# A change to a kernel

A Trainium2 kernel in Tile for eight cores. Each change is traced through the code before it is run; then its result is given, and at the end why.

## The inputs

From the reference program:

~~~python
kernel_name = 'mk_early_fusion_d1_tok_img2048_r4_7557e0'
~~~

The reference program's inputs, by name, type and shape, before any split over the cores:

~~~text
x: bfloat16 [64, 64, 64, 2]
txt: bfloat16 [64, 77, 512]
L0_tok_A: bfloat16 [64, 64, 64, 2]
L0_tok_B: bfloat16 [64, 64, 2]
L0_tok_log_dt: bfloat16 [64, 1]
L0_attn_w_qkv: bfloat16 [768, 512]
L0_attn_b_qkv: bfloat16 [768]
L0_attn_w_out: bfloat16 [512, 512]
L0_attn_b_out: bfloat16 [512]
L0_ffn_weight: bfloat16 [512, 512]
L0_ffn_bias: bfloat16 [512]
~~~

## The kernel

This version passes the check below. Lines that stand in the diff are not repeated here, as marked.

~~~python
from concourse import mybir
from concourse.masks import make_identity
from concourse.kernels.custom_comms.mesh import tile_mesh_alltoall_device
F32 = mybir.dt.float32
BF16 = mybir.dt.bfloat16
ALU = mybir.AluOpType
ACTF = mybir.ActivationFunctionType
AX = mybir.AxisListType
NC = 8
HL = 8
NB = 8
D = 512
ST = 64
SX = 77
S = ST + SX
NTXT = NB * SX
TXT_TILES = [(0, 128), (128, 128), (256, 128), (384, 128), (512, 104)]
GROUPS = [list(range(NC))]
def input_shard_spec():
    c = ("core_a", "core_b", "hbm")
    return {
        "x": (None, c, None, None),
        "txt": (c, None, None),
        "L0_tok_A": (c, None, None, None),
        "L0_tok_B": (c, None, None),
        "L0_tok_log_dt": (c, None),
    }
def kernel(tc, ins, outs):
    nc = tc.nc
    out = outs[0][:, :, :]
    ins = {k: v[tuple([slice(None)] * len(v.shape))] for k, v in ins.items()}
    V, A, G, PE, SY = nc.vector, nc.scalar, nc.gpsimd, nc.tensor, nc.sync
    from contextlib import ExitStack
    with ExitStack() as ctx:
        ctx.enter_context(nc.allow_non_contiguous_dma(reason="small strided loads"))
        ctx.enter_context(nc.allow_low_precision(reason="bf16 operands of fp32 accumulations"))
        cst = ctx.enter_context(tc.sbuf_pool(name="cst", bufs=1))
        wk = ctx.enter_context(tc.sbuf_pool(name="wk", bufs=2))
        big = ctx.enter_context(tc.sbuf_pool(name="big", bufs=1))
# ... lines 40 to 51 stand in the diff
        A.dma_start(out=Craw[:], in_=ins["x"])
        txt = []
        tflat = ins["txt"].rearrange("b t d -> (b t) d")
        for k, (o, n) in enumerate(TXT_TILES):
            t = big.tile([128, D], BF16, name=f"txt{k}")
            SY.dma_start(out=t[:n], in_=tflat[o:o + n])
            txt.append(t)
        wq = tk.tile([128, 6, D], BF16, name="wq")
        A.dma_start(out=wq[:], in_=ins["L0_attn_w_qkv"].rearrange("(m p) d -> p m d", p=128))
        wf = tk.tile([128, 4, D], BF16, name="wf")
        SY.dma_start(out=wf[:], in_=ins["L0_ffn_weight"].rearrange("(m p) d -> p m d", p=128))
        wo = tk.tile([128, 4, D], BF16, name="wo")
        SY.dma_start(out=wo[:], in_=ins["L0_attn_w_out"].rearrange("(m p) d -> p m d", p=128))
        bq = cst.tile([128, 6], BF16, name="bq")
        bsrc = ins["L0_attn_b_qkv"]
        for j in range(4):
            for pr in range(2):
                SY.dma_start(out=bq[32 * j:32 * j + 32, pr:4:2],
                             in_=bsrc[0:512].rearrange("(h j p r) -> j p r h", h=2, j=4, p=2)[j, pr])
        SY.dma_start(out=bq[:, 4:6], in_=bsrc[512:768].rearrange("(m p) -> p m", p=128))
        bvx = cst.tile([128, 2, 2], BF16, name="bvx")
        for j in range(4):
            for par in range(2):
                r0 = 32 * j + 16 * par
                SY.dma_start(out=bvx[r0:r0 + 16, :, 0], in_=bsrc[640:768].rearrange("(h j d) -> j d h", h=2, d=16)[j])
# ... lines 77 to 107 stand in the diff
            def mmq(ps, pairs, start):
                n = len(pairs)
                for q in range(4):
# ... lines 111 to 121 stand in the diff
            PE.transpose(bps[:], Bre[:].rearrange("h c n -> h (c n)"), idb[:HL, :HL])
            Bv = tk.tile([128, HL], BF16, name="Bv")
            V.tensor_copy(Bv[:], bps[:])
            Cre = tk.tile([64, HL, 2, ST], BF16, name="Cre")
            G.tensor_copy(Cre[:, :, 0, :], Craw[:, :, :, 0])
            G.tensor_scalar(Cre[:, :, 1, :], Craw[:, :, :, 1], -1.0, None, op0=ALU.mult)
            CT = tk.tile([128, HL, NC, 4, NB], BF16, name="CT")
            cps = mm.tile([128, HL, 64], BF16, name="cps", tag="mm")
            for h in range(HL):
                PE.transpose(cps[:, h, :], Cre[:, h, :, :].rearrange("p c n -> p (c n)"), idb[:64, :64])
            A.copy(CT[:, :, :, 0, :].rearrange("p h r c -> p (h r) c"),
                   cps[:].rearrange("p h (r c) -> p (h r) c", c=NB))
            def square(src, srcT, nm):
                Hb = tk.tile([128, HL, 128], BF16, name=f"{nm}b")
                HTb = tk.tile([128, HL, 128], BF16, name=f"{nm}Tb")
                for k in range(2):
                    h0 = 4 * k
                    p1 = tp.tile([128, 4, 128], F32, name="hp", tag="th", bufs=2)
                    mmq(p1, [(lambda q: srcT[:, h0 + q, :], lambda q: src[:, h0 + q, :])], True)
                    V.tensor_copy(Hb[:, h0:h0 + 4, :], p1[:])
                    p2 = tp.tile([128, 4, 128], F32, name="hp", tag="th", bufs=2)
                    mmq(p2, [(lambda q: src[:, h0 + q, :], lambda q: srcT[:, h0 + q, :])], True)
                    A.copy(HTb[:, h0:h0 + 4, :], p2[:])
                return Hb, HTb
            def times(Fb, FTb, Hb, HTb):
                for k in range(2):
                    h0 = 4 * k
                    mmq(Wp[k], [(lambda q: FTb[:, h0 + q, :], lambda q: Hb[:, h0 + q, :]),
                                (lambda q: idb[:], lambda q: Hb[:, h0 + q, :])], False)
# ... lines 151 to 156 stand in the diff
            FTb = tk.tile([128, HL, 128], BF16, name="FTb")
            for k in range(2):
                V.tensor_copy(Fb[:, 4 * k:4 * k + 4, :], Wp[k][:])
# ... lines 160 to 179 stand in the diff
                    V.tensor_tensor(x0[:], xp[:], Bv[:], op=ALU.add)
# ... lines 181 to 213 stand in the diff
        wsum = cst.tile([128, 1], F32, name="wsum")
        V.tensor_reduce(wsum[:], wf[:].rearrange("p m d -> p (m d)"), axis=AX.X, op=ALU.add, apply_absolute_value=True)
        ones32 = cst.tile([128, 128], F32, name="ones32")
        V.memset(ones32[:], 1.0)
        sps = mm.tile([128, 1], F32, name="sps", tag="mm")
        PE.matmul(sps[:], ones32[:], wsum[:], start=True, stop=True)
        scale = cst.tile([128, 1], F32, name="scale")
        V.tensor_scalar(scale[:], sps[:], 1.0 / (D * D), None, op0=ALU.mult)
        thr = cst.tile([128, 2], F32, name="thr")
        V.tensor_scalar(thr[:, 0:1], scale[:], 1e-10, 0.5, op0=ALU.add, op1=ALU.mult)
        V.tensor_scalar(thr[:, 1:2], scale[:], 1e-10, -0.5, op0=ALU.add, op1=ALU.mult)
# ... lines 225 to 232 stand in the diff
                          wo[:].rearrange("p m (h j q r) -> p (m h) q j r", h=2, j=4, q=2)[:, :, pr])
        wqT = big.tile([128, 4, 768], BF16, name="wqT")
        woT = big.tile([128, 4, D], BF16, name="woT")
        wfT = big.tile([128, 4, D], BF16, name="wfT")
        flip = 0
        wopv = wop[:].rearrange("p m h q j r -> p m (h q j r)")
        for (src, dst, nm) in ((wq, wqT, 6), (wopv, woT, 4), (wt, wfT, 4)):
            for m in range(nm):
                ps = mm.tile([128, 4, 128], BF16, name="wps", tag="mm")
                for kc in range(4):
                    PE.transpose(ps[:, kc, :], src[:, m, kc * 128:(kc + 1) * 128], idb[:])
                cp = (V.tensor_copy if flip else A.copy)
                if nm == 6 and m < 4:
                    for gg in range(2):
                        g = 2 * m + gg
                        d4 = dst[:, :, 0:512].rearrange("p k (h q j r) -> p k h q j r", h=2, q=2, j=4)[:, :, g // 4, :, g % 4]
                        cp(d4, ps[:, :, gg * 64:gg * 64 + 64].rearrange("p k (q r) -> p k q r", q=2))
                else:
                    cp(dst[:, :, m * 128:(m + 1) * 128], ps[:])
                flip ^= 1
        bqf = cst.tile([128, 6], F32, name="bqf")
        V.tensor_copy(bqf[:], bq[:])
        bop = mm.tile([1, D], F32, name="bop", tag="mm")
        for c in range(4):
            PE.matmul(bop[:], bvx[:, c // 2, 0:1], woT[:, c, :], start=c == 0, stop=c == 3)
        borow = cst.tile([1, D], BF16, name="borow")
        V.tensor_tensor(borow[:], bop[:], brow[:, 0, :], op=ALU.add)
        Sk = cst.tile([128, 8, 2, 16], BF16, name="Sk")
        G.tensor_copy(Sk[:], idb[:].rearrange("p (g d) -> p g d", d=16).unsqueeze(2).to_broadcast([128, 8, 2, 16]))
        pmask = cst.tile([128, 2], F32, name="pmask")
        V.tensor_reduce(pmask[:], id32[:].rearrange("p (j r d) -> p r j d", r=2, d=16), axis=AX.XY, op=ALU.add)
        rmask = cst.tile([128, 4, 2], F32, name="rmask")
        V.tensor_reduce(rmask[:], id32[:].rearrange("p (q r t) -> p q r t", r=2, t=16)[:, :, :, 0:13], axis=AX.X, op=ALU.add)
        DS = cst.tile([128, 2, 128], BF16, name="DS")
        DSr = cst.tile([128, 4, 128], BF16, name="DSr")
        G.memset(DS[:], 0.0)
        G.memset(DSr[:], 0.0)
        for bb in range(2):
            for par in range(2):
                for rep in range(2):
# ... lines 273 to 279 stand in the diff
        def layernorm_T(src, n, eng, ps, dst_tag="xn"):
            st = wk.tile([128, 6], F32, name="st", tag="st", bufs=4)
# ... lines 282 to 291 stand in the diff
                PE.transpose(ps[:, kc, :n], xn[:n, kc * 128:(kc + 1) * 128], idb[:n, :n])
            return ps
# ... lines 294 to 300 stand in the diff
        kb_x = tk.tile([128, NTXT], BF16, name="kb_x")
        kzt = big.tile([128, 2, NB, 2, ST], BF16, name="kzt")
        kzx = big.tile([128, 2, NB, 2, 64], BF16, name="kzx")
        kzr = big.tile([128, 2, NB, 2, 16], BF16, name="kzr")
        G.memset(kzr[:], 0.0)
        Vt = big.tile([128, NB, 8, 2, 16], BF16, name="Vt")
        Vx = big.tile([128, NB, 8, 2, 16], BF16, name="Vx")
# ... lines 308 to 327 stand in the diff
                    A.activation(kz_out(c, b0, nbt, 0), pv[:, :, 0:64], ACTF.Copy, scale=pmask[:, 0:1])
                    V.tensor_scalar(kz_out(c, b0, nbt, 1), pv[:, :, 0:64], pmask[:, 1:2], None, op0=ALU.mult)
# ... lines 330 to 335 stand in the diff
                for kc in range(4):
                    for r in range(2):
                        PE.matmul(ps[64 * r:64 * r + 64, b].rearrange("p g d -> p (g d)"), lhs(kc, b0 + b), wqT[:, kc, 640:768],
                                  start=kc == 0 and b == 0, stop=kc == 3, skip_group_check=True)
            for par in range(2):
                r = slice(par * 64, par * 64 + 64)
                (A.copy if par else V.tensor_copy)(Vout[r, b0:b0 + 4, :, par, :].rearrange("p b g d -> p (b g) d"),
# ... lines 343 to 349 stand in the diff
        G.memset(xTr[:], 0.0)
        for r in range(2):
            G.tensor_copy(xTr[:, :, :, r, 0:13], xTx[:, :, 0:NTXT].rearrange("p k (b t) -> p k b t", t=SX)[:, :, :, 64:77])
        for s in range(2):
            ps = mm.tile([128, 8, 16], F32, name="vrp", tag="mm")
            for bqi in range(4):
                b = 4 * s + bqi
                for kc in range(4):
                    PE.matmul(ps[32 * bqi:32 * bqi + 32].rearrange("p g d -> p (g d)"),
                              xTr[:, kc, b].rearrange("p r t -> p (r t)"),
                              wqT[:, kc, 640:768], start=kc == 0, stop=kc == 3)
            vrs = wk.tile([128, 8, 16], BF16, name="vrs", tag="vrs", bufs=2)
            A.copy(vrs[:], ps[:])
# ... lines 363 to 397 stand in the diff
                PE.matmul(o, kz[r, c // 2, b].rearrange("p r t -> p (r t)"), qT[r, c, b, :], start=i == 0, stop=True, skip_group_check=True)
            return f
        def rem_region(s, c):
            def f(j, o, i):
                r = slice(32 * j, 32 * j + 32)
                for bqi in range(4):
                    b = 4 * s + bqi
                    PE.matmul(o[32 * bqi:32 * bqi + 32], kzr[r, c // 2, b].rearrange("p r t -> p (r t)"), qT[r, c, b, :],
                              start=i == 0, stop=True, skip_group_check=True)
            return f
        sends = []
        def post(t, m, is_tok):
            if is_tok:
                n = 128
                cols = lambda c: aT[:, c, 2 * m:2 * m + 2].rearrange("p b s -> p (b s)")
            else:
                o, n = TXT_TILES[m]
                cols = lambda c: aTx[:, c, o:o + n]
            ps = mm.tile([128, D], F32, name="ops", tag="mm")
            PE.matmul(ps[:n], ones1[:, :n], borow[:], start=True, stop=False, skip_group_check=True)
            if is_tok:
                for i in range(4):
                    PE.matmul(ps[:, i * 128:(i + 1) * 128], rec2[:, i, 2 * m:2 * m + 2].rearrange("p c r h -> p (c r h)"), idb[:],
                              start=False, stop=False, skip_group_check=True)
            else:
# ... lines 423 to 429 stand in the diff
            for c in range(4):
                PE.matmul(ps[:n], yT[:, c, :n], wfT[:, c, :], start=False, stop=c == 3, skip_group_check=True)
            o_t = wk.tile([128, D], BF16, name="o_t", tag="o_t", bufs=9)
            A.copy(o_t[:n], ps[:n])
            ev = every[t]
            with tc.collective(replica_groups=GROUPS, shared_outs=[ev[:]], sems=1) as cc:
                (rs,) = cc.sems
                inc = cc.remote_dma_broadcast_einops(ev[:n], o_t[:n], remote_sem=rs, repeat="R p f -> S p R f")
                cc.wait_inc(rs, inc, acquire=[ev[:]])
            if is_tok:
                for c2 in range(2):
                    dst = out.rearrange("(r b) s d -> b s r d", r=NC)[2 * m + c2, 0:ST]
                    SY.dma_start(out=dst, in_=ev[64 * c2:64 * c2 + 64])
            else:
                f = o
                while f < o + n:
                    b = f // SX
                    e = min(o + n, (b + 1) * SX)
                    dst = out.rearrange("(r b) s d -> b s r d", r=NC)[b, ST + f - b * SX:ST + e - b * SX]
                    SY.dma_start(out=dst, in_=ev[f - o:e - o])
                    f = e
        aTx = big.tile([128, 4, NTXT], BF16, name="aTx")
        plan = {1: [(True, 0), (False, 0)], 3: [(True, 1), (False, 1)], 4: [(False, 2)], 5: [(True, 2)], 6: [(False, 3)], 7: [(True, 3), (False, 4)]}
        slot = 0
# ... lines 454 to 473 stand in the diff
                for bb, b in enumerate((2 * bp, 2 * bp + 1)):
                    s, bqi = b // 4, b % 4
                    for j in range(4):
                        w = DS[:, bb, 32 * j:32 * j + 32]
                        for tl in range(2):
                            PE.matmul(o, w, exs[bb][:, tl * 4 + c, j, :], start=first, stop=False, skip_group_check=True)
                            first = False
                        PE.matmul(o, DSr[:, bqi, 32 * j:32 * j + 32], exr[:, s, c, j, :], start=False,
                                  stop=bb == 1 and j == 3, skip_group_check=True)
            rcp = wk.tile([128, S], BF16, name="rcp", tag="rcp", bufs=2)
            V.reciprocal(rcp[:], den[:])
            for bb, b in enumerate((2 * bp, 2 * bp + 1)):
# ... lines 486 to 492 stand in the diff
                            o = num[32 * j:32 * j + 32, c2, :]
                            g = 4 * (c // 2) + j
                            for tl, Vb in enumerate((Vt, Vx)):
                                PE.matmul(o, Vb[:, b, g].rearrange("p r d -> p (r d)"), exs[bb][:, tl * 4 + c, j, :],
                                          start=tl == 0, stop=False, skip_group_check=True)
# ... lines 498 to 505 stand in the diff
                                  start=True, stop=True, skip_group_check=True)
                    V.tensor_tensor(aT[:, 2 * cp:2 * cp + 2, b, :], rb[:, :, 0:ST], nb_[:, :, 0:ST], op=ALU.mult)
                    V.tensor_tensor(aTx[:, 2 * cp:2 * cp + 2, b * SX:(b + 1) * SX], rb[:, :, ST:S], nb_[:, :, ST:S], op=ALU.mult)
                for (is_tok, m) in plan.get(b, []):
                    post(slot, m, is_tok)
                    slot += 1
~~~

## The check

Each version is built for the chip and then run in the instruction-level simulator with its race detector on. The run must end, and the outputs must be finite and agree with the reference within bounds. A version can fail by a data race, a semaphore race, a deadlock, NaN or inf, wrong values, a read of memory that it has not written, or a refusal by the build. The simulator fills memory that was never written with NaN and refuses most reads of bytes that still belong to an earlier tile. Tile gives a tile its slot at its first write; tiles of one tag take their slots in the order in which the code first writes them, while other ready work may be reordered; a deadlock over slots is found when the kernel is built.

## Change 1, to the kernel above

~~~diff
--- before.py
+++ after.py
@@ -40,12 +40,12 @@
         mm = ctx.enter_context(tc.psum_pool(name="mm", bufs=2))
         early = ExitStack()
         tk = early.enter_context(tc.sbuf_pool(name="tk", bufs=1))
+        ldt = cst.tile([128, HL], BF16, name="ldt")
+        SY.dma_start(out=ldt[:], in_=ins["L0_tok_log_dt"].rearrange("h o -> o h").broadcast_to([128, HL]))
         Araw = tk.tile([128, HL, ST, 2], BF16, name="Araw")
         a_src = ins["L0_tok_A"].rearrange("h i j c -> i h j c")
         SY.dma_start(out=Araw[0:64], in_=a_src)
         A.dma_start(out=Araw[64:128], in_=a_src)
-        ldt = cst.tile([128, HL], BF16, name="ldt")
-        SY.dma_start(out=ldt[:], in_=ins["L0_tok_log_dt"].rearrange("h o -> o h").broadcast_to([128, HL]))
         Braw = tk.tile([HL, ST, 2], BF16, name="Braw")
         SY.dma_start(out=Braw[:], in_=ins["L0_tok_B"])
         Craw = tk.tile([64, HL, ST, 2], BF16, name="Craw")
@@ -77,31 +77,33 @@
         brow = cst.tile([1, 2, D], BF16, name="brow")
         SY.dma_start(out=brow[:, 0, :], in_=ins["L0_attn_b_out"].unsqueeze(0))
         SY.dma_start(out=brow[:, 1, :], in_=ins["L0_ffn_bias"].unsqueeze(0))
+        idb = cst.tile([128, 128], BF16, name="idb")
+        make_identity(nc, idb[:])
         id32 = cst.tile([128, 128], F32, name="id32")
         make_identity(nc, id32[:])
-        idb = cst.tile([128, 128], BF16, name="idb")
-        make_identity(nc, idb[:])
-        nhalf = cst.tile([128, 1], F32, name="nhalf")
-        V.memset(nhalf[:], -0.5)
-        eps = cst.tile([128, 1], F32, name="eps")
-        V.memset(eps[:], 1e-5)
+        warm = cst.tile([128, 1], F32, name="warm")
+        V.memset(warm[:], 0.0)
+        A.activation(warm[:], warm[:], ACTF.Exp)
         ones1 = cst.tile([1, 128], BF16, name="ones1")
         V.memset(ones1[:], 1.0)
         with tc.psum_pool(name="tokp", bufs=1) as tp:
             dt = cst.tile([128, HL], F32, name="dt")
             A.activation(dt[:], ldt[:], ACTF.Exp)
-            sg = cst.tile([128, 2, HL], F32, name="sg")
-            V.tensor_scalar(sg[:, 0, :], dt[:], 0.5, None, op0=ALU.mult)
-            V.tensor_scalar(sg[:, 1, :], dt[:], -0.5, None, op0=ALU.mult)
-            Gf = tk.tile([128, HL, 128], F32, name="Gf")
-            def bc(k, lo, hi):
-                return sg[lo:hi, k, :].unsqueeze(2).to_broadcast([hi - lo, HL, 64])
-            V.tensor_tensor(Gf[0:64, :, 0:64], Araw[0:64, :, :, 0], bc(0, 0, 64), op=ALU.mult)
-            G.tensor_tensor(Gf[0:64, :, 64:128], Araw[0:64, :, :, 1], bc(1, 0, 64), op=ALU.mult)
-            V.tensor_tensor(Gf[64:128, :, 0:64], Araw[64:128, :, :, 1], bc(0, 64, 128), op=ALU.mult)
-            G.tensor_tensor(Gf[64:128, :, 64:128], Araw[64:128, :, :, 0], bc(0, 64, 128), op=ALU.mult)
+            sgf = cst.tile([128, HL], F32, name="sgf")
+            V.tensor_scalar(sgf[:], dt[:], 0.5, None, op0=ALU.mult)
+            shl = cst.tile([128, 2, HL], BF16, name="shl")
+            V.tensor_copy(shl[:, 0, :], sgf[:])
+            V.tensor_tensor(shl[:, 1, :], sgf[:], shl[:, 0, :], op=ALU.subtract)
+            sI = [tk.tile([128, HL, 128], BF16, name=f"sI{k}") for k in range(2)]
+            for k, e in ((0, V), (1, G)):
+                e.tensor_tensor(sI[k][:], idb[:].unsqueeze(1).to_broadcast([128, HL, 128]),
+                                shl[:, k, :].unsqueeze(2).to_broadcast([128, HL, 128]), op=ALU.mult)
+            Ab = tk.tile([128, HL, 128], BF16, name="Ab")
+            V.tensor_copy(Ab[0:64, :, 0:64], Araw[0:64, :, :, 0])
+            A.mul(Ab[0:64, :, 64:128], Araw[0:64, :, :, 1], -1.0)
+            V.tensor_copy(Ab[64:128, :, 0:64], Araw[64:128, :, :, 1])
+            A.copy(Ab[64:128, :, 64:128], Araw[64:128, :, :, 0])
             Gb = tk.tile([128, HL, 128], BF16, name="Gb")
-            V.tensor_copy(Gb[:], Gf[:])
             GTb = tk.tile([128, HL, 128], BF16, name="GTb")
             Wp = [tp.tile([128, 4, 128], F32, name=f"Wp{k}") for k in range(2)]
             WTp = [tp.tile([128, 4, 128], F32, name=f"WTp{k}") for k in range(2)]
@@ -111,11 +113,14 @@
                     for j, (l, r) in enumerate(pairs):
                         PE.matmul(ps[:, q, :], l(q), r(q), start=(start and q == 0 and j == 0),
                                   stop=(j == n - 1), skip_group_check=True)
+            def scaled(k, part):
+                h0 = 4 * k
+                mmq(WTp[k], [(lambda q: Ab[:, h0 + q, :], lambda q: sI[part][:, h0 + q, :])], part == 0)
+                mmq(Wp[k], [(lambda q: sI[part][:, h0 + q, :], lambda q: Ab[:, h0 + q, :])], part == 0)
             for k in range(2):
-                h0 = 4 * k
-                mmq(WTp[k], [(lambda q: Gf[:, h0 + q, :], lambda q: id32[:])], True)
-                A.copy(GTb[:, h0:h0 + 4, :], WTp[k][:])
-                mmq(Wp[k], [(lambda q: id32[:], lambda q: Gf[:, h0 + q, :])], True)
+                scaled(k, 0)
+                A.copy(GTb[:, 4 * k:4 * k + 4, :], WTp[k][:])
+                V.tensor_copy(Gb[:, 4 * k:4 * k + 4, :], Wp[k][:])
             Bre = tk.tile([HL, 2, ST], BF16, name="Bre")
             V.tensor_copy(Bre[:], Braw[:].rearrange("h n c -> h c n"))
             bps = mm.tile([128, HL], BF16, name="bps", tag="mm")
@@ -151,6 +156,8 @@
                     mmq(WTp[k], [(lambda q: Fb[:, h0 + q, :], lambda q: HTb[:, h0 + q, :]),
                                  (lambda q: idb[:], lambda q: HTb[:, h0 + q, :])], False)
             H1, H1T = square(Gb, GTb, "H1")
+            for k in range(2):
+                scaled(k, 1)
             times(Gb, GTb, H1, H1T)
             H2, H2T = square(H1, H1T, "H2")
             Fb = tk.tile([128, HL, 128], BF16, name="Fb")
@@ -160,20 +167,29 @@
                 A.copy(FTb[:, 4 * k:4 * k + 4, :], WTp[k][:])
             times(Fb, FTb, H2, H2T)
             Xb = tk.tile([128, HL, 128], BF16, name="Xb")
-            for j in range(9):
-                last = j == 8
+            kS = tk.tile([128, NC, 4, NB, HL], BF16, name="kS")
+            def kblock(i):
+                kp = tp.tile([128, HL, NC, NB], F32, name="kp", tag="th", bufs=2)
+                for h in range(HL):
+                    PE.matmul(kp[:, h], Xb[:, h, :], CT[:, h, :, i, :], start=h == 0, stop=True, skip_group_check=True)
+                if i == 3:
+                    V.tensor_copy(kS[:, 0:4, i].rearrange("p r c h -> p h r c"), kp[:, :, 0:4])
+                    A.copy(kS[:, 4:8, i].rearrange("p r c h -> p h r c"), kp[:, :, 4:8])
+                else:
+                    (A.copy)(kS[:, :, i].rearrange("p r c h -> p h r c"), kp[:])
+            for j in range(8):
                 Wb = tk.tile([128, HL, 128], BF16, name="Wb", tag="Wb", bufs=2)
                 WTs = tk.tile([128, HL, 128], BF16, name="WTs", tag="WTs", bufs=2)
                 for k in range(2):
                     h0 = 4 * k
                     V.tensor_copy(Wb[:, h0:h0 + 4, :], Wp[k][:])
-                    if not last:
+                    if j < 7:
                         A.mul(WTs[:, h0:h0 + 4, :], WTp[k][:], float(2 ** j))
                         mmq(Wp[k], [(lambda q: WTs[:, h0 + q, :], lambda q: Wb[:, h0 + q, :])], False)
-                        if j < 7:
+                        if j < 6:
                             mmq(WTp[k], [(lambda q: Wb[:, h0 + q, :], lambda q: WTs[:, h0 + q, :])], False)
                 if j == 0:
-                    xp = mm.tile([128, HL], F32, name="xp0", tag="mm")
+                    xp = tp.tile([128, HL], F32, name="xp0", tag="th", bufs=2)
                     for h in range(HL):
                         PE.matmul(xp[:, h:h + 1], WTs[:, h, :], Bv[:, h:h + 1], start=h == 0, stop=True, skip_group_check=True)
                     x0 = tk.tile([128, HL], F32, name="x0")
@@ -181,33 +197,20 @@
                     V.tensor_tensor(Xb[:, :, 0], x0[:], dt[:], op=ALU.mult)
                 if j < 7:
                     L = 2 ** j
-                    xp = mm.tile([128, HL, L], F32, name="xp", tag="mm")
+                    xp = tp.tile([128, HL, L], F32, name="xp", tag="th", bufs=2)
                     for h in range(HL):
                         PE.matmul(xp[:, h, :], WTs[:, h, :], Xb[:, h, 0:L], start=h == 0, stop=True, skip_group_check=True)
                     V.scalar_tensor_tensor(Xb[:, :, L:2 * L], xp[:], 2.0, Xb[:, :, 0:L], op0=ALU.mult, op1=ALU.add)
-                elif j == 7:
-                    xp = mm.tile([128, HL, NC, NB], F32, name="cp", tag="mm")
-                    for h in range(HL):
-                        PE.matmul(xp[:, h], Wb[:, h, :], CT[:, h, :, 0, :], start=h == 0, stop=True, skip_group_check=True)
-                    V.scalar_tensor_tensor(CT[:, :, :, 1, :].rearrange("p h r c -> p (h r) c"),
-                                           xp[:].rearrange("p h r c -> p (h r) c"), 256.0,
-                                           CT[:, :, :, 0, :].rearrange("p h r c -> p (h r) c"), op0=ALU.mult, op1=ALU.add)
                 else:
-                    for k in range(2):
-                        xp = mm.tile([128, 4, NC, 2 * NB], F32, name="cp2", tag="mm")
-                        for q in range(4):
-                            PE.matmul(xp[:, q], Wb[:, 4 * k + q, :], CT[:, 4 * k + q, :, 0:2, :], start=q == 0, stop=True, skip_group_check=True)
-                        ct = CT[:, 4 * k:4 * k + 4].rearrange("p h r i c -> p (h r) (i c)")
-                        V.scalar_tensor_tensor(ct[:, :, 16:32], xp[:].rearrange("p h r c -> p (h r) c"), 512.0,
-                                               ct[:, :, 0:16], op0=ALU.mult, op1=ALU.add)
-            kS = tk.tile([128, NC, 4, NB, HL], BF16, name="kS")
-            kSf = kS[:].rearrange("p r i c h -> p h (r i c)")
-            for hp in range(4):
-                kp = tp.tile([128, 2, 256], F32, name="kp", tag="th", bufs=2)
-                for q in range(2):
-                    h = 2 * hp + q
-                    PE.matmul(kp[:, q, :], Xb[:, h, :], CT[:, h].rearrange("p r i c -> p (r i c)"), start=q == 0, stop=True, skip_group_check=True)
-                (V.tensor_copy if hp % 2 == 0 else A.copy)(kSf[:, 2 * hp:2 * hp + 2, :], kp[:])
+                    kblock(0)
+                    for i in range(3):
+                        for k in range(2):
+                            xp = tp.tile([128, 4, NC, NB], F32, name="cp", tag="th", bufs=2)
+                            for q in range(4):
+                                PE.matmul(xp[:, q], Wb[:, 4 * k + q, :], CT[:, 4 * k + q, :, i, :], start=q == 0, stop=True, skip_group_check=True)
+                            V.scalar_tensor_tensor(CT[:, 4 * k:4 * k + 4, :, i + 1, :], xp[:], 256.0,
+                                                   CT[:, 4 * k:4 * k + 4, :, i, :], op0=ALU.mult, op1=ALU.add)
+                        kblock(i + 1)
         recv = tk.tile([128, NC, 4, NB, HL], BF16, name="recv")
         tile_mesh_alltoall_device(tc, recv[:].rearrange("p r i c h -> p r (i c h)"),
                                   kS[:].rearrange("p r i c h -> p r (i c h)"), replica_groups=GROUPS)
@@ -225,8 +228,8 @@
         wneg = tk.tile([128, 4, D], BF16, name="wneg")
         V.tensor_scalar(wneg[:], wf[:], thr[:, 1:2], None, op0=ALU.is_lt)
         wt = tk.tile([128, 4, D], BF16, name="wt")
-        V.scalar_tensor_tensor(wt[:].rearrange("p m d -> p (m d)"), wf[:].rearrange("p m d -> p (m d)"), thr[:, 0:1],
-                               wneg[:].rearrange("p m d -> p (m d)"), op0=ALU.is_gt, op1=ALU.subtract)
+        V.tensor_scalar(wt[:], wf[:], thr[:, 0:1], None, op0=ALU.is_gt)
+        G.tensor_tensor(wt[:], wt[:], wneg[:], op=ALU.subtract)
         wop = tk.tile([128, 4, 2, 2, 4, 32], BF16, name="wop")
         for pr in range(2):
             G.tensor_copy(wop[:, :, :, pr].rearrange("p m h j r -> p (m h) j r"),
@@ -273,7 +276,7 @@
                     o = bb * 16 + rep * 8 + par
                     G.memset(DS[par * 64:par * 64 + 64, bb, o:o + 103:34], 1.0)
                     for q in (bb, bb + 2):
-                        V.tensor_copy(DSr[:, q, o:o + 103:34], rmask[:, q, par:par + 1].to_broadcast([128, 4]))
+                        G.tensor_copy(DSr[:, q, o:o + 103:34], rmask[:, q, par:par + 1].to_broadcast([128, 4]))
         Bsel = cst.tile([128, 4, 2, 8, 16], BF16, name="Bsel")
         for bb in range(2):
             G.tensor_copy(Bsel[:, :, bb], idb[:].rearrange("p (c b e m) -> p c b e m", b=2, e=2, m=8)[:, :, bb, 0].unsqueeze(3).to_broadcast([128, 4, 8, 16]))
@@ -282,10 +285,8 @@
             V.bn_stats(st[:n], src)
             mv = wk.tile([128, 2], F32, name="mv", tag="mv", bufs=4)
             V.bn_aggr(mv[:n], st[:n])
-            ve = wk.tile([128, 1], F32, name="ve", tag="ve", bufs=4)
-            V.tensor_scalar(ve[:n], mv[:n, 1:2], 1e-5, None, op0=ALU.add)
             rs = wk.tile([128, 1], F32, name="rs", tag="rs", bufs=4)
-            G.tensor_tensor(rs[:n], ve[:n], nhalf[:n], op=ALU.pow)
+            G.tensor_scalar(rs[:n], mv[:n, 1:2], 1e-5, -0.5, op0=ALU.add, op1=ALU.pow)
             xn = wk.tile([128, D], BF16, name="xn", tag="xn", bufs=3)
             eng.tensor_scalar(xn[:n], src, mv[:n, 0:1], rs[:n], op0=ALU.subtract, op1=ALU.mult)
             for kc in range(4):
@@ -294,7 +295,7 @@
         xTx = tk.tile([128, 4, NTXT + 8], BF16, name="xTx")
         G.memset(xTx[:, :, NTXT:], 0.0)
         for k, (o, n) in enumerate(TXT_TILES):
-            ps = layernorm_T(txt[k][:n], n, G, mm.tile([128, 4, 128], BF16, name="lnps", tag="mm"))
+            ps = layernorm_T(txt[k][:n], n, V, mm.tile([128, 4, 128], BF16, name="lnps", tag="mm"))
             (V.tensor_copy if k % 2 else A.copy)(xTx[:, :, o:o + n], ps[:, :, :n])
         qT = big.tile([128, 4, NB, S], BF16, name="qT")
         kb_t = tk.tile([128, NB * ST], BF16, name="kb_t")
@@ -308,20 +309,20 @@
         Vr = big.tile([128, NB, 8, 2, 16], BF16, name="Vr")
         G.memset(Vt[:], 0.0)
         G.memset(Vx[:], 0.0)
-        def qkv(xT, segs, q_out, kb, kz_out):
+        def qkv(xT, segs, q_out, kb, kz_out, bank):
             for (o, n, b0, nbt) in segs:
                 for c in range(4):
-                    ps = mm.tile([128, 512], F32, name="qps", tag="mm")
+                    ps = bank("qps")
                     for kc in range(4):
                         PE.matmul(ps[:, :n], wqT[:, kc, c * 128:(c + 1) * 128], xT(kc, o, n), start=kc == 0, stop=kc == 3)
                     t = n // nbt
                     V.tensor_scalar(q_out(c, b0, nbt), ps[:, :n].rearrange("p (b t) -> p b t", t=t), bqf[:, c:c + 1], None, op0=ALU.add)
-                ps = mm.tile([128, 512], F32, name="kps", tag="mm")
+                ps = bank("kps")
                 for kc in range(4):
                     PE.matmul(ps[:, :n], wqT[:, kc, 512:640], xT(kc, o, n), start=kc == 0, stop=kc == 3)
                 V.tensor_scalar(kb[:, o:o + n], ps[:, :n], bqf[:, 4:5], None, op0=ALU.add)
                 for c in range(2):
-                    ps = mm.tile([128, 512], F32, name="kxp", tag="mm")
+                    ps = bank("kxp")
                     PE.matmul(ps[:, :n], Sk[:, 4 * c:4 * c + 4].rearrange("p g r d -> p (g r d)"), kb[:, o:o + n], start=True, stop=True)
                     t = n // nbt
                     pv = ps[:, :n].rearrange("p (b t) -> p b t", t=t)
@@ -330,6 +331,14 @@
                     if t > 64:
                         for par in range(2):
                             V.tensor_scalar(kzr[:, c, b0:b0 + nbt, par, 0:13], pv[:, :, 64:77], pmask[:, par:par + 1], None, op0=ALU.mult)
+        def mm_bank(nm):
+            return mm.tile([128, 512], F32, name=nm, tag="mm")
+        banks = [0]
+        def any_bank(nm):
+            banks[0] += 1
+            if banks[0] % 3 == 0:
+                return mm_bank(nm)
+            return pp.tile([128, 512], F32, name=nm, tag="sc", bufs=3)
         def vproj(lhs, Vout, b0):
             ps = mm.tile([128, 4, 8, 16], F32, name="vps", tag="mm")
             for b in range(4):
@@ -343,7 +352,7 @@
                                                    ps[r].rearrange("p b g d -> p (b g) d"))
         qkv(lambda kc, o, n: xTx[:, kc, o:o + n], [(0, 308, 0, 4), (308, 308, 4, 4)],
             lambda c, b0, n: qT[:, c, b0:b0 + n, ST:S], kb_x,
-            lambda c, b0, n, par: kzx[:, c, b0:b0 + n, par, :])
+            lambda c, b0, n, par: kzx[:, c, b0:b0 + n, par, :], mm_bank)
         for b0 in (0, 4):
             vproj(lambda kc, b: xTx[:, kc, b * SX:b * SX + 64], Vx, b0)
         xTr = tk.tile([128, 4, NB, 2, 16], BF16, name="xTr")
@@ -363,35 +372,33 @@
             for q in range(4):
                 for par in range(2):
                     G.tensor_scalar(Vr[:, 4 * s + q, :, par, :], vrs[:], rmask[:, q, par:par + 1], None, op0=ALU.mult)
+        pp = ctx.enter_context(tc.psum_pool(name="pp", bufs=1))
         xTt = tk.tile([128, 4, NB * ST], BF16, name="xTt")
         rec2 = big.tile([128, 4, NB, NC, HL], BF16, name="rec2")
         for c in range(NB):
             (V.tensor_copy, G.tensor_copy, V.tensor_copy, A.copy)[c % 4](rec2[:, :, c], recv[:, :, :, c, :].rearrange("p r i h -> p i r h"))
-        for m in range(4):
-            ps = mm.tile([128, 4, 128], BF16, name="rps", tag="mm")
-            for i in range(4):
-                PE.transpose(ps[:, i, :], rec2[:, i, 2 * m:2 * m + 2].rearrange("p c r h -> p (c r h)"), idb[:])
-            ps2 = layernorm_T(ps[:].rearrange("p i l -> p (i l)"), 128, V, mm.tile([128, 4, 128], BF16, name="lnps", tag="mm"))
-            (V.tensor_copy if m % 2 else A.copy)(xTt[:, :, m * 128:(m + 1) * 128], ps2[:])
-        qkv(lambda kc, o, n: xTt[:, kc, o:o + n], [(0, 512, 0, 8)],
-            lambda c, b0, n: qT[:, c, b0:b0 + n, 0:ST], kb_t,
-            lambda c, b0, n, par: kzt[:, c, b0:b0 + n, par, :])
-        for b0 in (0, 4):
-            vproj(lambda kc, b: xTt[:, kc, b * ST:b * ST + 64], Vt, b0)
+        for half in range(2):
+            for m in (2 * half, 2 * half + 1):
+                ps = pp.tile([128, 4, 128], BF16, name="rps", tag="sc", bufs=3)
+                for i in range(4):
+                    PE.transpose(ps[:, i, :], rec2[:, i, 2 * m:2 * m + 2].rearrange("p c r h -> p (c r h)"), idb[:])
+                ps2 = layernorm_T(ps[:].rearrange("p i l -> p (i l)"), 128, V, pp.tile([128, 4, 128], BF16, name="lnps", tag="av", bufs=2))
+                (V.tensor_copy if m % 2 else A.copy)(xTt[:, :, m * 128:(m + 1) * 128], ps2[:])
+            qkv(lambda kc, o, n: xTt[:, kc, o:o + n], [(256 * half, 256, 4 * half, 4)],
+                lambda c, b0, n: qT[:, c, b0:b0 + n, 0:ST], kb_t,
+                lambda c, b0, n, par: kzt[:, c, b0:b0 + n, par, :], any_bank)
+            vproj(lambda kc, b: xTt[:, kc, b * ST:b * ST + 64], Vt, 4 * half)
         early.close()
         at = ctx.enter_context(tc.sbuf_pool(name="at", bufs=1))
         aT = big.tile([128, 4, NB, ST], BF16, name="aT")
         exr = at.tile([128, 2, 4, 4, S], BF16, name="exr")
         every = [at.tile([128, NC, D], BF16, name=f"ev{t}", tag="ev", bufs=6) for t in range(9)]
-        sc_ps = ctx.enter_context(tc.psum_pool(name="scp", bufs=2))
-        av_ps = ctx.enter_context(tc.psum_pool(name="avp", bufs=2))
-        def scores(regions, jj, dst):
+        def scores(regions, j, dst):
             n = len(regions)
-            sc = sc_ps.tile([128, 2, 512], F32, name="sc", tag="sc")
+            sc = pp.tile([128, 512], F32, name="sc", tag="sc", bufs=3)
             for i, f in enumerate(regions):
-                for j2 in range(2):
-                    f(2 * jj + j2, sc[:, j2, i * S:(i + 1) * S], i)
-            A.activation(dst, sc[:, :, 0:n * S].rearrange("p j (n s) -> p j n s", s=S), ACTF.Exp, scale=0.25)
+                f(j, sc[:, i * S:(i + 1) * S], i)
+            A.activation(dst, sc[:, 0:n * S].rearrange("p (n s) -> p n s", s=S), ACTF.Exp, scale=0.25)
         def main_region(kz, b, c):
             def f(j, o, i):
                 r = slice(32 * j, 32 * j + 32)
@@ -423,7 +430,7 @@
                 PE.matmul(ps[:n], idb[:n, :n], txt[m][:n], start=False, stop=False, skip_group_check=True)
             for c in range(4):
                 PE.matmul(ps[:n], cols(c), woT[:, c, :], start=False, stop=c == 3, skip_group_check=True)
-            ps2 = layernorm_T(ps[:n], n, V, mm.tile([128, 4, 128], BF16, name="lnps", tag="mm"))
+            ps2 = layernorm_T(ps[:n], n, V, pp.tile([128, 4, 128], BF16, name="lnps", tag="ln", bufs=1))
             yT = wk.tile([128, 4, 128], BF16, name="yT", tag="yT", bufs=3)
             V.tensor_scalar(yT[:, :, :n], ps2[:, :, :n], scale[:], None, op0=ALU.mult)
             PE.matmul(ps[:n], ones1[:, :n], brow[:, 1, :], start=False, stop=False, skip_group_check=True)
@@ -454,20 +461,19 @@
         for bp in range(4):
             if bp % 2 == 0:
                 s = bp // 2
-                for jj in range(2):
+                for j in range(4):
                     for c0 in (0, 2):
-                        scores([rem_region(s, c) for c in (c0, c0 + 1)], jj,
-                               exr[:, s, c0:c0 + 2, 2 * jj:2 * jj + 2, :].rearrange("p c j s -> p j c s"))
+                        scores([rem_region(s, c) for c in (c0, c0 + 1)], j, exr[:, s, c0:c0 + 2, j, :])
             exs = []
             for b in (2 * bp, 2 * bp + 1):
                 ex = at.tile([128, 8, 4, S], BF16, name="ex", tag="ex", bufs=3)
                 regs = [main_region(kz, b, c) for kz in (kzt, kzx) for c in range(4)]
                 for i0 in (0, 3, 6):
                     i1 = min(8, i0 + 3)
-                    for jj in range(2):
-                        scores(regs[i0:i1], jj, ex[:, i0:i1, 2 * jj:2 * jj + 2, :].rearrange("p c j s -> p j c s"))
+                    for j in range(4):
+                        scores(regs[i0:i1], j, ex[:, i0:i1, j, :])
                 exs.append(ex)
-            den = av_ps.tile([128, S], F32, name="den", tag="av")
+            den = pp.tile([128, S], F32, name="den", tag="av", bufs=2)
             for c in range(4):
                 o = den[32 * c:32 * c + 32]
                 first = True
@@ -486,7 +492,7 @@
                 s, bqi = b // 4, b % 4
                 rr = slice(32 * bqi, 32 * bqi + 32)
                 for cp in range(2):
-                    num = av_ps.tile([128, 2, S], F32, name="num", tag="av")
+                    num = pp.tile([128, 2, S], F32, name="num", tag="av", bufs=2)
                     for c2 in range(2):
                         c = 2 * cp + c2
                         for j in range(4):
@@ -498,8 +504,8 @@
                             PE.matmul(o, Vr[:, b, g].rearrange("p r d -> p (r d)"), exr[:, s, c, j, :],
                                       start=False, stop=True, skip_group_check=True)
                     nb_ = wk.tile([128, 2, S], BF16, name="nb_", tag="nb_", bufs=2)
-                    V.tensor_copy(nb_[:], num[:])
-                    rb = av_ps.tile([128, 2, S], F32, name="rb", tag="av")
+                    (V.tensor_copy if cp else A.copy)(nb_[:], num[:])
+                    rb = pp.tile([128, 2, S], F32, name="rb", tag="av", bufs=2)
                     for c2 in range(2):
                         c = 2 * cp + c2
                         PE.matmul(rb[:, c2, :], Bsel[:, c, bb].rearrange("p m d -> p (m d)"), rcp[:],
~~~

### Trace

1. Hunks in diff order.
   - The `ldt` load moves ahead of `Araw`.
   - `idb` is built before `id32`. `nhalf` and `eps` go, and `warm` arrives.
   - `sg` and `Gf` (fp32) become `sgf`, `shl` (hi/lo bf16), `sI[0..1]` and `Ab`.
   - `scaled(k, part)` fills `WTp`/`Wp`. Part 1 comes after the `H1` square.
   - The power loop runs 8 trips instead of 9. `kblock` and the `CT` steps use tokp tag `th`.
   - `wt` is split over V and G, the `DSr` copy goes to G, and `rs` becomes a G `tensor_scalar`. Text layernorms use V.
   - `qkv` takes `bank`. Pool `pp` has tags `sc` 3, `av` 2, `ln` 1.
   - The token path runs in halves, `scores` goes per `j`, and `nb_` alternates A and V.

2. First hunks. `ldt` is written by its DMA before `A.activation(dt[:], ldt[:], ACTF.Exp)`. `warm` is set to 0 by V, then read and written by A with exp(0)=1. `nhalf` had its printed reader in `layernorm_T`, and that reader is removed. No printed line reads `eps`.

3. Does `Ab` with `sI` reproduce `Gf`? The old quadrants were +0.5·dt·Re, −0.5·dt·Im, +0.5·dt·Im, +0.5·dt·Re. `Ab` holds Re, −Im (`A.mul(..., -1.0)`), Im, Re, so all four quadrants of all 128 partitions are written. `sI[part]` is diagonal with shl[:, part, h]. The matmul is lhsT.T @ rhs: `WTp` = Ab^T·s and `Wp` = s·Ab, which are G^T and G. The low half is sgf minus its bf16 rounding, so the two parts carry dt to about 16 bits. Names are written before use: `idb` and `shl` come before `sI`.

4. Accumulation bits in `WTp`/`Wp`. Each is [128,4,128] fp32, 2048 bytes, one bank. In part 0, q=0 has start=True, which clears the bank; q=1..3 find clear bits and overwrite. The Trainium skill's PSUM page says a matmul without the flag adds where the bit is set. Part 1 has start=False for all q and therefore adds. `GTb` and `Gb` copy part 0 before that; Tile orders the later PE write behind those reads. `square` writes `th` banks only, so no flag clears these four banks in between.
   `Gb` lacks the low part. Does that spoil the result? It enters only quadratic and later terms, and `Gb` was already rounded to bf16. The leading term in `Wp` receives both parts before `Fb` is copied. The extra error is of the same order as a bf16 rounding.

5. Power loop by hand. W' = W + 2^j W², with M^(2^j) = I + 2^(j+1) W_j.
   - j=0: `Wp` and `WTp` are updated, and `Xb` column 0 grows to 2.
   - j=5: `WTp` receives its last update (j<6).
   - j=6: `WTs` reads that value, `Wp` becomes W_7, and `Xb` reaches 128 columns (L=64).
   - j=7: `Wb` = W_7. `WTs` is never written and never read, so it takes no slot.
   
   Then CT[i+1] = CT[i] + 256·W_7^T·CT[i], one factor M^128 each for i=0,1,2. Formerly i=2,3 came from M^256 (512·W_8) acting on i=0,1, which gives the same powers. `kblock(0)` runs after all 128 columns exist.

6. `kblock` shapes. `kp` is 8·8·8 = 512 fp32, exactly one bank. Each h writes 64 columns; h=0 carries start and the rest overwrite. `kS[:, :, i]` as (h r c) has steps 1, 256, 8, three free dims, matching `kp`. For i=3, V takes r 0..3 and A takes r 4..7, so all r are filled. V and A share that bank; would they collide? Tile serializes two engines on one bank of a tensor, so the reads do not overlap.
   The `CT` update operands are [128,4,8,8], three free dims. In `CT` h step 256 = 8·32 merges with r. `xp` is PSUM and the other input SBUF, so only one PSUM tensor input.
   Tiles of `th` in the order of their first writes: kp0, cp, cp, kp1, and so on. Each tile has its reader right behind it, and no tile waits on a later one.

7. PSUM totals. During tokp: 4 W banks + `th` 2 + `mm` 2 = 8. Later `mm` 2 + `sc` 3 + `av` 2 + `ln` 1 = 8, with tokp already closed by its `with`. `pp` enters `ctx` while `early` is open, and `early` later closes `tk`. `tk` is SBUF and `pp` is PSUM, so the `tk` release does not sit under `pp` in its memory.
   SBUF: `Gf` removes 4 KiB, while `sI` adds 4 KiB and `Ab` 2 KiB, a net 2 KiB in `tk`. The printed large tiles sum to under about 190 KiB against about 208, so growth is not a concern.

8. Elementwise swaps. `wt` = (wf>thr0), then G subtracts `wneg`, giving the same ternary values, SBUF only. The `DSr` copies on G follow G's memset, and Tile orders overlapping tiles anyway. `rs` = (var+1e-5)^−0.5 on G from SBUF immediates, the formula of the removed `ve` pair. The Trainium skill does not say whether an immediate `pow` is accepted there; G already used `pow` in tensor form. This remains a small open point. G never receives a PSUM operand: `src` in PSUM goes to `V.bn_stats` and to `eng`, which is V.

9. Token halves. half=0: m=0,1 write `xTt` columns 0..255; `qkv` reads (0,256,0,4) with t=64, and `vproj` reads b=0..3, columns 0..255. half=1: columns 256..511, b 4..7. All of `qT[..., 0:ST]`, `kzt` and `Vt` are covered.
   `any_bank` sends every third tile to `mm` and the others to `sc`; `pp` is bound before its first call, and the text `qkv` uses `mm_bank`. Each half makes 7 tiles, each evacuated before its slot is needed again. `rps` (sc) has its last reader, the write of `xn`, before `lnps` (av) is filled, so no wait cycle forms.

10. `scores`. Three regions take 3·141 = 423 of 512 columns. Region 0 starts, and regions 1 and 2 overwrite under cleared bits. For `rem_region`, i=0 starts each of the four quadrants; i=1 then finds clear bits in every one.
    Could two row tiles write one bank together? Row tile is j, and one `sc` tile now serves only one j; neighbouring j values use different rotating slots. Reuse three tiles later waits for A's Exp read. Destinations `ex[:, i0:i1, j, :]` cover i 0..7 and j 0..3, and `exr` covers both c0 and all j.

11. Tail. `den`, `num` and `rb` share `av` with 2 slots, as the former av_ps pool had: `den` is freed by `V.reciprocal`, and `num` by the `nb_` copy before `rb` is consumed. In `post`, `ops` sits in `mm` and `lnps` in `ln`; the single `ln` slot is freed by the `yT` read, which needs no later `ln` tile. A's `nb_` copy is ordered before V's multiply. No new collective, semaphore or remote write appears.

12. Weighing. No fault follows from the printed lines. The riskiest new access is part 1 accumulating onto `Wp`/`WTp` after they are read; `part == 0` as the start flag and the untouched banks between close it. Remaining doubt lies in G's immediate `pow` and in tolerance. The forecast is a pass.

Verdict before the run: it passes the check (chance of passing: 80 in 100).

### Result

The version was refused by the build.

~~~text
AssertionError: tensor_scalar on nc.gpsimd: op0=add and op1=pow must each be one of bypass, add, subtract, mult, max, min, is_equal, is_gt, is_ge, is_le, is_lt, the Pool engine's TENSOR_SCALAR op set (neuron-cc: NCC_IXCG966 "Instruction engine check failed (Pool)"; a bit-vector op pair is a Vector-engine-only form there, NCC_IBIR766). not_equal and the bit-vector ops run on nc.vector.tensor_scalar; divide, pow, mod and abs_max on neither engine's tensor_scalar
~~~

## Trying a fix

The build refuses a `tensor_scalar` on the Pool engine whose `op1` is `pow`; its list for that engine holds `add` but not `pow`, and it says that `pow` runs on neither engine's `tensor_scalar`. The change set this off in `layernorm_T`, with `G.tensor_scalar(rs[:n], mv[:n, 1:2], 1e-5, -0.5, op0=ALU.add, op1=ALU.pow)`. Step 8 left that form as an open point. Moving the line to `V` would therefore not help. A repair must raise variance plus 1e-5 to the power -0.5 by an accepted instruction. The starting kernel did so with `ve` and `G.tensor_tensor` against `nhalf`, so both the sum and the constant tile must return. No other printed `tensor_scalar` uses `pow`; `eps` has no printed reader and stays removed.

~~~diff
--- before.py
+++ after.py
@@ -82,4 +82,6 @@
         id32 = cst.tile([128, 128], F32, name="id32")
         make_identity(nc, id32[:])
+        nhalf = cst.tile([128, 1], F32, name="nhalf")
+        V.memset(nhalf[:], -0.5)
         warm = cst.tile([128, 1], F32, name="warm")
         V.memset(warm[:], 0.0)
@@ -287,5 +289,7 @@
             V.bn_aggr(mv[:n], st[:n])
             rs = wk.tile([128, 1], F32, name="rs", tag="rs", bufs=4)
-            G.tensor_scalar(rs[:n], mv[:n, 1:2], 1e-5, -0.5, op0=ALU.add, op1=ALU.pow)
+            ve = wk.tile([128, 1], F32, name="ve", tag="ve", bufs=4)
+            V.tensor_scalar(ve[:n], mv[:n, 1:2], 1e-5, None, op0=ALU.add)
+            G.tensor_tensor(rs[:n], ve[:n], nhalf[:n], op=ALU.pow)
             xn = wk.tile([128, D], BF16, name="xn", tag="xn", bufs=3)
             eng.tensor_scalar(xn[:n], src, mv[:n, 0:1], rs[:n], op0=ALU.subtract, op1=ALU.mult)
~~~

The only `pow` is again a Pool `tensor_tensor` on two SBUF tiles, the form that passed before the change. `nhalf` is filled before any layernorm, and `ve` has one reader close behind its write, so its four slots cannot form a cycle. The two tiles need only a few bytes per partition. The remaining risk is a fault hidden behind the build stop, in the token halves, the `pp` banks or the power loop; steps 5, 7, 9 and 10 speak against one. Chance of passing: 84 in 100.

The patched version passed the check.

The run confirms that the version builds and passes with `pow` back in `tensor_tensor`; it was not run on a chip. The patch cures the fault for the check and gives up only the fused `rs` line. "both the sum and the constant tile must return" is too strong: by the Trainium skill's page "ScalarE: Activation LUTs" an ACTIVATE takes a bias, so a `Sqrt` of variance plus 1e-5 followed by `V.reciprocal` would need neither a separate sum nor `nhalf`. No run tried that form. No run tested the two hunks apart.

## Why change 1 failed

The rule comes from the message: each op of a `tensor_scalar` has to be in the op set of that instruction on its engine, and one legal op does not carry the other. What protected these lines before the change was the split: a lone `add` on V, then `pow` as a Pool `tensor_tensor` with the exponent held in a tensor.

On a chip. The build refuses this version, so no program exists and nothing reaches a chip.

The trace in hindsight. Step 8 went wrong. It saw the right line and left it as "a small open point", with "G already used `pow` in tensor form" beside it. A `tensor_tensor` op says nothing of `tensor_scalar`, a different instruction with its own op list. The old code was a warning in itself: it kept a whole `nhalf` tile of -0.5 and a separate add on V merely to feed `pow` as a tensor operand. Step 12 repeated the doubt and still forecast a pass.

Another slip: step 8 speaks of "SBUF immediates", but 1e-5 and -0.5 are instruction immediates, and of the inputs only `mv` is in SBUF. The bank total of step 7, 2 + 3 + 2 + 1 = 8, recounts correctly, and the patched version passed with those pools unchanged.

To carry over. When a change puts an op into a `tensor_scalar`, for instance by fusing a `tensor_tensor` into it, check each of its ops against the op set of that instruction on that engine: by the message, `pow` is in neither the Pool's nor the Vector engine's `tensor_scalar`.
